# A change to a kernel

A Trainium2 kernel in raw Bass. Each change is traced through the code before it is run; then its result is given, and at the end why.

## The inputs

The reference program's inputs, by name, type and shape:

~~~text
x: float32 [50000, 128]
src: int32 [12500]
dst: int32 [12500]
edge_attr_128: float32 [12500, 128]
edge_attr_20: float32 [12500, 20]
edge_weight: float32 [12500]
L0_gnn_bn_weight: float32 [128]
L0_gnn_bn_bias: float32 [128]
L0_gnn_bn_mean: float32 [128]
L0_gnn_bn_var: float32 [128]
L0_gnn_t: float32 []
L0_gnn_W1: float32 [128, 256]
L0_gnn_b1: float32 [256]
L0_gnn_ln_weight: float32 [256]
L0_gnn_ln_bias: float32 [256]
L0_gnn_W2: float32 [256, 128]
L0_gnn_b2: float32 [128]
L1_gnn_w1: float32 [128, 128]
L1_gnn_b1: float32 [128]
L1_gnn_w2: float32 [128, 128]
L1_gnn_b2: float32 [128]
L1_gnn_gamma: float32 [128]
L1_gnn_beta: float32 [128]
L2_gnn_W_in2f: float32 [128, 128]
L2_gnn_W_f1: float32 [20, 128]
L2_gnn_b_f1: float32 [128]
L2_gnn_W_f2: float32 [128, 128]
L2_gnn_b_f2: float32 [128]
L2_gnn_W_o1: float32 [128, 128]
L2_gnn_b_o1: float32 [128]
L2_gnn_W_o2: float32 [128, 128]
L2_gnn_b_o2: float32 [128]
L3_gnn_W1l: float32 [128, 128]
L3_gnn_b1l: float32 [128]
L3_gnn_W1r: float32 [128, 128]
L3_gnn_W2l: float32 [128, 128]
L3_gnn_b2l: float32 [128]
L3_gnn_W2r: float32 [128, 128]
~~~

## The kernel

This version passes the check below. Parts that the changes do not touch are left out, as marked.

~~~python
import concourse.bass as bass
import numpy as np
from concourse import mybir
from contextlib import ExitStack
F32, BF16, I32 = mybir.dt.float32, mybir.dt.bfloat16, mybir.dt.int32
ALU, ACT, AX = mybir.AluOpType, mybir.ActivationFunctionType, mybir.AxisListType
N, E, D, RBF = 50000, 12500, 128, 20
P, R = 125, 4
G = P * R
NG, EG = N // G, E // G
SPLIT = 112
U = 4
# ... lines 13 to 25 left out
        self.slot = c % U
# ... lines 27 to 34 left out
def wait(eng, sem, at, per=1, late=0, base=0):
# ... lines 36 to 55 left out
def rows(table, at, base=0):
    ap = table[bass.ds(at.n * G + base, G), :] if not at.fixed() else table[at.n * G + base:at.n * G + base + G, :]
# ... lines 58 to 61 left out
class Kit:
    def __init__(self, nc):
        self.nc, self.taken = nc, []
    def sem(self, name):
        self.taken.append(self.nc.alloc_semaphore(name=name))
# ... lines 67 to 71 left out
def sem_list(K, name, n=U):
    return [K.sem(f"{name}{i}") for i in range(n)]
def setup(nc, K, I):
# ... lines 75 to 78 left out
    K.ident = keep("ident", [128, 128])
    K.eps, K.one, K.tiny = keep("eps", [128, 1]), keep("one", [128, 1]), keep("tiny", [128, 1])
    K.bn_sum, K.fold, K.bs, K.bo = keep("bn_sum", [128, 2]), keep("fold", [128, 8]), keep("bs", [128, 1]), keep("bo", [128, 1])
    K.spc, K.alone = keep("spc", [128, 128]), keep("alone", [128, 128])
    K.ones3 = keep("ones3", [128, 128], BF16)
    K.ones_all = K.ones3
    K.col = {n: i for i, n in enumerate(COLS)}
    K.cols = keep("cols", [128, len(COLS)])
    K.mats = keep("mats", [128, 1920])
    K.W1c, K.W2 = K.mats[:, 0:256], K.mats[:, 256:512].rearrange("p (h n) -> p h n", h=2)
    K.wi = {n: i for i, n in enumerate(WEIGHTS)}
    K.bo2_rows = K.mats[:, 1792:1920]
    K.wf1 = keep("wf1", [RBF, 128])
    K.bias, K.bias_y, K.bias_o = keep("bias", [128, 640], BF16), keep("bias_y", [128, 512], BF16), keep("bias_o", [128, 512], BF16)
    K.twice = keep("twice", [128, 128])
    K.same = keep("same", [128, E + 1], BF16)
    idx = keep("idx", [P, 3, EG, R], I32)
    K.src, K.dst, nxt = idx[:, 0], idx[:, 1], idx[:, 2]
    K.from_, K.first, K.of_h3, K.to_s, K.to_d, K.slot = [keep(n, [P, EG, R], I32) for n in
                                                         ("from_", "first_", "of_h3", "to_s", "to_d", "d_slot")]
    K.c = lambda n: K.cols[:, K.col[n]:K.col[n] + 1]
    K.W = lambda n: K.mats[:, 512 + 128 * K.wi[n]:640 + 128 * K.wi[n]]
    with ExitStack() as ctx:
# ... lines 102 to 110 left out
        with nc.Block() as block:
# ... lines 112 to 135 left out
            def _(pool):
# ... lines 137 to 141 left out
                nc.gpsimd.iota(K.slot[:, :, :], pattern=[[G, EG], [1, R]], base=N, channel_multiplier=R).then_inc(slots, 1)
# ... lines 143 to 145 left out
            def _(dve):
                chain = [0]
                def link(ins):
                    chain[0] += 1
                    ins.then_inc(made, 1)
                    dve.wait_ge(made, chain[0])
                link(nc.vector.memset(K.one[:, :], 1.0))
                link(nc.vector.memset(K.ones3[:, :], 1.0))
                dve.wait_ge(mats_in, 16)
                link(nc.vector.reduce_sum(mean[:, 0:1], K.W1c, AX.X))
                link(nc.vector.tensor_scalar(mean[:, 1:2], mean[:, 0:1], 1.0 / 256, None, ALU.mult))
                link(nc.vector.tensor_scalar(K.W1c, K.W1c, mean[:, 1:2], None, ALU.subtract))
                link(nc.vector.reduce_sum(mean2[:, 0:2], K.W2, AX.X))
                link(nc.vector.tensor_scalar(mean2[:, 2:4], mean2[:, 0:2], 1.0 / 128, None, ALU.mult))
                for h in range(2):
                    link(nc.vector.tensor_scalar(K.W2[:, h, :], K.W2[:, h, :], mean2[:, 2 + h:3 + h], None, ALU.subtract))
                dve.wait_ge(rows_in, 16)
                for a, b in ((0, 256), (256, 384)):
                    link(nc.vector.reduce_sum(mean[:, 0:1], rows_[:, a:b], AX.X))
                    link(nc.vector.tensor_scalar(mean[:, 1:2], mean[:, 0:1], 1.0 / (b - a), None, ALU.mult))
                    link(nc.vector.tensor_scalar(rows_[:, a:b], rows_[:, a:b], mean[:, 1:2], None, ALU.subtract))
                link(nc.vector.tensor_copy(part[0][:, :], rows_[:, :]))
                link(nc.vector.tensor_tensor(rest[0][:, :], rows_[:, :], part[0][:, :], ALU.subtract))
                link(nc.vector.tensor_copy(part[1][:, :], rest[0][:, :]))
                link(nc.vector.tensor_tensor(rest[1][:, :], rest[0][:, :], part[1][:, :], ALU.subtract))
                link(nc.vector.tensor_copy(part[2][:, :], rest[1][:, :]))
                dve.wait_ge(consts, 3)
                link(nc.vector.tensor_scalar(K.twice[:, :], K.ident[:, :], 2.0, -2.0 / 128, ALU.mult, ALU.add))
                link(nc.vector.tensor_scalar(K.bias[:, :], part[0][:, :], K.ident[:, 0:1], None, ALU.mult))
                for i in (1, 2):
                    link(nc.vector.scalar_tensor_tensor(out=K.bias[:, :], in0=part[i][:, :], scalar=K.ident[:, i:i + 1],
                                                        in1=K.bias[:, :], op0=ALU.mult, op1=ALU.add))
                nc.vector.memset(mean[:, 0:1], 0.0).then_inc(split, 1)
                dve.wait_ge(sq, 2)
                link(nc.vector.tensor_tensor(K.c("s0"), K.c("tmp"), K.c("bn_weight"), ALU.mult))
                link(nc.vector.tensor_tensor(K.c("o0"), K.c("s0"), K.c("bn_mean"), ALU.mult))
                link(nc.vector.tensor_tensor(K.c("o0"), K.c("bn_bias"), K.c("o0"), ALU.subtract))
                dve.wait_ge(idx_in, 16)
                link(nc.vector.tensor_tensor(fl[:, :, :], K.dst, nxt, ALU.is_equal))
                link(nc.vector.tensor_scalar(fl2[:, :, :], fl[:, :, :], float(NOWHERE), None, ALU.mult))
                link(nc.vector.tensor_tensor(K.to_d[:, :, :], K.dst, fl2[:, :, :], ALU.add))
def scatter_rows(nc, pool, table, idx, data, sem, limit):
    for g in range(EG):
        for r in range(R):
            pool.indirect_dma_start(out=table, out_offset=bass.IndirectOffsetOnAxis(ap=idx[:, g, r:r + 1], axis=0),
                                    in_=data(g, r), in_offset=None, bounds_check=limit,
                                    oob_is_err=False).then_inc(sem, 16)
def gather_rows(nc, pool, data, table, idx, sem, before=lambda g: None):
    for g in range(EG):
        before(g)
        for r in range(R):
            pool.indirect_dma_start(out=data(g, r), out_offset=None, in_=table,
                                    in_offset=bass.IndirectOffsetOnAxis(ap=idx[:, g, r:r + 1], axis=0)).then_inc(sem(g), 16)
def steps(n, stages):
    lag = max(s[0] for s in stages)
    for i in range(n + lag):
        for late, stage in stages:
            if 0 <= i - late < n:
                stage(i - late)
def past(eng, sem, t, per=1):
    if t >= 0:
        eng.wait_ge(sem, (t + 1) * per)
def past_slot(eng, sems, t, per):
    if t >= 0:
        eng.wait_ge(sems[t % len(sems)], (t // len(sems) + 1) * per)
def spread_cols(ap, n):
    return ap.rearrange("p (r o) -> p r o", o=1).to_broadcast([P, R, n])
def walk(seq, stages, ahead=6):
    lag = max(s[0] for s in stages)
    for i in range(-ahead, len(seq) + lag):
        for late, kind, stage in stages:
            q = i - late
            if 0 <= q < len(seq):
                if kind == "all":
                    stage(q)
                elif seq[q][0] == kind:
                    stage(q, seq[q][1])
def gen_all(nc, K):
    ctx = ExitStack()
    def sb(n, shape, dt=F32, k=2):
        return [ctx.enter_context(nc.sbuf_tensor(f"g_{n}{i}", shape, dt)) for i in range(k)]
    def sem(n):
        return K.sem(f"g_{n}")
# ... lines 229 to 236 stand in the diff
    for q, (kind, _) in enumerate(seq):
        if kind == "node":
            fills[q % NX] += 1
            landed[q] = 16 * fills[q % NX]
    with ctx:
        X = sb("x", [128, G], k=NX)
        HT, SQ, Z, ZT = sb("hT", [128, G]), sb("sq", [P, R, 256]), sb("z", [P, R, 256]), sb("zT", [128, 2, G])
        SQO = sb("sqo", [P, R, D])
        SS, LS, RS, SO, LO, RD = [sb(n, [P, R]) for n in ("ss", "ls", "rs", "so", "lo", "rd")]
        X1 = sb("x1", [P, R, D], k=U)
        zero = sb("zero", [P, R * D], k=1)[0]
        node = sb("node", [P, N // P], I32, k=1)[0]
        pen = sb("pen", [128, E], BF16, k=1)[0]
        dT = sb("dT", [128, CH + 1], I32)
        XS, XD, AT = sb("xs", [P, R, D], k=3), sb("xd", [P, R, D], k=3), sb("at", [128, G], k=3)
        HN, MS, LG, MX, DD, EX, ME, DEN, NUM, AG = (sb("hn", [128, G]), sb("ms", [128, G]), sb("lg", [128, G]), sb("mx", [128, G + 1]),
                                                    sb("dd", [128, 2, G]), sb("ex", [128, 2, G]), sb("me", [128, G]), sb("den", [128, G]),
                                                    sb("num", [128, G]), sb("ag", [128, G]))
        pY, pZ, pO, pE = K.ps[0:3], K.pairs[3], K.ps[3:5], K.ps[5]
        x_in, stored = sem_list(K, "g_xin", NX), sem_list(K, "g_stored")
        xs_in, xd_in, at_in, dT_in = sem_list(K, "g_xs", 3), sem_list(K, "g_xd", 3), sem_list(K, "g_at", 3), sem_list(K, "g_dT", 2)
        hid, y, sq, red, ls, rs, z, zT, zr, o, sqo, so, lo, rd, x1, zeroed, cleared = [sem(n) for n in (
            "hid", "y", "sq", "red", "ls", "rs", "z", "zT", "zr", "o", "sqo", "so", "lo", "rd", "x1", "zeroed", "cleared")]
        xsT, hn, xdT, xdc, m2, ms, lg, mx0, mx, c1, d1, d2, ex, me, den, num, lden, inv, ag, ha, same, pens = [sem(n) for n in (
            "xsT", "hn", "xdT", "xdc", "m2", "ms", "lg", "mx0", "mx", "c1", "d1", "d2", "ex", "me", "den", "num", "lden", "inv",
            "ag", "ha", "same", "pens")]
        noded, map_init, map_set, map_got = [sem(n) for n in ("noded", "map_init", "map_set", "map_got")]
        with nc.Block() as block:
            @block.gpsimd
            def _(pool):
                nc.gpsimd.iota(node[:, :], pattern=[[1, N // P]], base=0, channel_multiplier=N // P).then_inc(noded, 1)
                for g in range(EG):
                    past(pool, xsT, g - 3)
                    for r in range(R):
                        pool.indirect_dma_start(out=XS[g % 3][:, r, :], out_offset=None, in_=K.I["x"],
                                                in_offset=bass.IndirectOffsetOnAxis(ap=K.src[:, g, r:r + 1], axis=0)).then_inc(xs_in[g % 3], 16)
                    past(pool, xdT, g - 3)
# ... lines 274 to 283 stand in the diff
                def load(q, t):
                    past(sp, o, q - NX)
                    sp.dma_start(X[q % NX][:, :], K.I["xT"][128 * t:128 * t + 128, :]).then_inc(x_in[q % NX], 16)
                def attr(q, g):
                    past(sp, m2, g - 3)
                    sp.dma_start(AT[g % 3][:, :], K.I["aT"][128 * g:128 * g + 128, :]).then_inc(at_in[g % 3], 16)
                def store(q):
                    kind, t = seq[q]
                    base = G * t + (N if kind == "edge" else 0)
                    past(sp, x1, q)
                    move(sp, K.x1[base:base + G, :].rearrange("(p r) d -> p (r d)", p=P),
                         X1[q % U][:, :, :].rearrange("p r d -> p (r d)"), stored[q % U])
                def clear(q, t):
                    move(sp, K.acc[G * t:G * t + G, :].rearrange("(p r) d -> p (r d)", p=P), zero[:, :], cleared)
                def ids(i):
                    past(sp, same, i - 2)
                    sp.dma_start(dT[i % 2][:, :], K.I["dpad"][CH * i:CH * i + CH + 1, :].rearrange("e o -> o e").to_broadcast(
                        [128, CH + 1])).then_inc(dT_in[i % 2], 16)
                def ids_of(q, g):
                    if g % 5 == 0 and g // 5 + 1 < 5:
                        ids(g // 5 + 1)
                load(0, 0)
                load(1, 1)
                ids(0)
                sp.wait_ge(noded, 1)
                sp.dma_start(K.M.rearrange("(p n) o -> p (n o)", p=P), node[:, :]).then_inc(map_init, 16)
                sp.wait_ge(zeroed, 1)
                walk(seq, [(-3, "node", lambda q, t: t > 1 and load(q, t)), (-5, "edge", attr), (-5, "edge", ids_of),
                           (6, "all", store), (6, "node", clear)])
                move(sp, K.acc[N:N + G, :].rearrange("(p r) d -> p (r d)", p=P), zero[:, :], cleared)
                sp.wait_ge(cleared, 32 * NG + 32)
                for i in range(U):
                    sp.wait_ge(stored[i], 32 * ((len(seq) - i + U - 1) // U))
            @block.tensor
            def _(pe):
                def first(q, b):
                    kind, t = seq[q]
                    if b == 0:
                        past(pe, ha if kind == "edge" else hid, t if kind == "edge" else q)
                    past(pe, z, 2 * q + b - 3)
                    bank = pY[(2 * q + b) % 3]
                    nc.tensor.matmul(bank[0:P, :], K.ones_all[:, 0:P], K.bias_y[:, :], start=True, stop=False)
                    for j in range(2):
                        c = P * (2 * b + j)
                        m = nc.tensor.matmul(bank[0:P, 256 * j:256 * j + 256], HT[q % 2][:, c:c + P], K.W1c, start=False, stop=j == 1)
                    m.then_inc(y, 1)
                def turn_z(q):
                    past(pe, z, 2 * q + 1)
                    past(pe, zr, q - 1)
                    for h in range(2):
                        for j in range(R):
                            m = nc.tensor.transpose(pZ[:, 512 * h + P * j:512 * h + P * j + P], Z[q % 2][:, j, 128 * h:128 * h + 128],
                                                    K.ident[0:P, 0:P])
                    m.then_inc(zT, 1)
                def second(q):
                    past(pe, x1, q - 2)
                    nc.tensor.matmul(pO[q % 2][0:P, :], K.ones_all[:, 0:P], K.bias_o[:, :], start=True, stop=False)
                    for j in range(R):
                        nc.tensor.matmul(pO[q % 2][0:P, D * j:D * j + D], X[q % NX][:, P * j:P * j + P], K.twice[:, :], start=False, stop=False)
                    past(pe, zr, q)
                    for j in range(R):
                        for h in range(2):
                            m = nc.tensor.matmul(pO[q % 2][0:P, D * j:D * j + D], ZT[q % 2][:, h, P * j:P * j + P], K.W2[:, h, :],
                                                 start=False, stop=j == R - 1 and h == 1)
                    m.then_inc(o, 1)
                def turn_xs(q, g):
                    past_slot(pe, xs_in, g, 64)
                    past(pe, hn, g - 1)
                    past(pe, xdc, edge_before(q, 5) if edge_before(q, 5) is not None else -1)
                    for j in range(R):
                        m = nc.tensor.transpose(pE[:, P * j:P * j + P], XS[g % 3][:, j, :], K.ident[0:P, 0:P])
                    m.then_inc(xsT, 1)
                def turn_xd(q, g):
                    past_slot(pe, xd_in, g, 64)
                    past(pe, hn, head_before(q))
                    for j in range(R):
                        m = nc.tensor.transpose(pE[:, P * j:P * j + P], XD[g % 3][:, j, :], K.ident[0:P, 0:P])
                    m.then_inc(xdT, 1)
                def edge_before(q, ahead):
                    done = [seq[p][1] for p in range(len(seq)) if seq[p][0] == "edge" and p - 1 < q - ahead]
                    return done[-1] if done else None
                def head_before(q):
                    return [seq[p][1] for p in range(len(seq)) if seq[p][0] == "edge" and p - 5 <= q - 1][-1]
                walk(seq, [(4, "all", second), (-5, "edge", turn_xs), (-1, "edge", turn_xd), (1, "all", lambda q: first(q, 0)),
                           (1, "all", lambda q: first(q, 1)), (2, "all", turn_z)])
            @block.scalar
            def _(act):
                def hidden(q):
                    kind, t = seq[q]
                    if kind == "node":
                        act.wait_ge(x_in[q % NX], landed[q])
                    else:
                        past(act, xdc, t)
                    past(act, y, 2 * (q - 2) + 1)
                    nc.scalar.activation(HT[q % 2][:, :], X[q % NX][:, :], ACT.Relu, bias=K.c("o0"), scale=K.c("s0")).then_inc(hid, 1)
                def squares(q, b):
                    past(act, y, 2 * q + b)
                    past(act, red, q - 2)
                    nc.scalar.activation(SQ[q % 2][:, 2 * b:2 * b + 2, :].rearrange("p r d -> p (r d)"), pY[(2 * q + b) % 3][0:P, :],
                                         ACT.Square).then_inc(sq, 1)
                def log(q):
                    past(act, red, q)
                    past(act, rs, q - 2)
                    nc.scalar.activation(LS[q % 2][:, :], SS[q % 2][:, :], ACT.Ln, bias=K.eps[0:P, :], scale=1.0 / 256).then_inc(ls, 1)
                def root(q):
                    past(act, ls, q)
                    past(act, z, 2 * (q - 2) + 1)
                    nc.scalar.activation(RS[q % 2][:, :], LS[q % 2][:, :], ACT.Exp, scale=-0.5).then_inc(rs, 1)
                def relu(q):
                    past(act, zT, q)
                    past(act, o, q - 2)
                    for h in range(2):
                        a = nc.scalar.activation(ZT[q % 2][:, h, :], pZ[:, 512 * h:512 * h + G], ACT.Relu,
                                                 bias=K.c(f"c{h}"), scale=K.c(f"g{h}"))
                    a.then_inc(zr, 1)
                def squares_o(q):
                    past(act, o, q)
                    past(act, so, q - 2)
                    nc.scalar.activation(SQO[q % 2][:, :, :].rearrange("p r d -> p (r d)"), pO[q % 2][0:P, :], ACT.Square).then_inc(sqo, 1)
                def log_o(q):
                    past(act, so, q)
                    past(act, rd, q - 2)
                    nc.scalar.activation(LO[q % 2][:, :], SO[q % 2][:, :], ACT.Ln, bias=K.eps[0:P, :], scale=1.0 / 128).then_inc(lo, 1)
                def root_o(q):
                    past(act, lo, q)
                    past(act, x1, q - 2)
                    nc.scalar.activation(RD[q % 2][:, :], LO[q % 2][:, :], ACT.Exp, scale=-0.5).then_inc(rd, 1)
                def head(q, g):
                    past(act, xsT, g)
                    past(act, m2, g - 2)
                    nc.scalar.activation(HN[g % 2][:, :], pE[:, 0:G], ACT.Relu, bias=K.c("o0"), scale=K.c("s0")).then_inc(hn, 1)
                def own(q, g):
                    past(act, xdT, g)
                    past(act, o, q - NX)
                    nc.scalar.activation(X[q % NX][:, :], pE[:, 0:G], ACT.Copy).then_inc(xdc, 1)
                def logit(q, g):
                    past(act, ms, g)
                    past(act, d2, g - 2)
                    nc.scalar.activation(LG[g % 2][:, :], MS[g % 2][:, :], ACT.Copy, scale=K.c("t")).then_inc(lg, 1)
                def expo(q, g):
                    past(act, d2, g)
                    past(act, num, g - 2)
                    nc.scalar.activation(EX[g % 2][:, :, :], DD[g % 2][:, :, :], ACT.Exp).then_inc(ex, 1)
                def invert(q, g):
                    past(act, num, g)
                    past(act, ag, g - 2)
                    nc.scalar.activation(ME[g % 2][:, :], DEN[g % 2][:, :], ACT.Ln, bias=K.tiny[:, :]).then_inc(lden, 1)
                    past(act, lden, g)
                    nc.scalar.activation(ME[g % 2][:, :], ME[g % 2][:, :], ACT.Exp, scale=-1.0).then_inc(inv, 1)
                nc.scalar.preload_act_table_set("natural_log_exp_and_others")
                walk(seq, [(0, "edge", own), (0, "all", hidden), (4, "all", squares_o), (1, "all", lambda q: squares(q, 0)),
                           (1, "all", lambda q: squares(q, 1)), (2, "all", relu), (1, "all", log), (4, "all", log_o), (4, "all", root_o),
                           (1, "all", root), (-5, "edge", head), (-4, "edge", logit), (-3, "edge", expo), (-1, "edge", invert)])
            @block.vector
            def _(dve):
                def reduce(q):
                    past(dve, sq, 2 * q + 1)
# ... lines 441 to 516 left out
                walk(seq, [(0, "edge", join), (1, "all", reduce), (4, "all", reduce_o), (1, "all", lambda q: scale(q, 0)),
                           (1, "all", lambda q: scale(q, 1)), (4, "all", apply),
                           (-5, "edge", runs_of), (-4, "edge", message), (-3, "edge", maximum), (-2, "edge", sums), (-1, "edge", share)])
class Norm:
    def __init__(self, nc, K, name, ctx):
        self.nc, self.K = nc, K
# ... lines 523 to 558 left out
def cut(big, n, fixed, shift=0):
    return big[:, n * G + shift:n * G + G + shift] if fixed else big[:, bass.ds(n * G + shift, G)]
# ... lines 561 to 566 left out
def segment_heads(nc, K, name, QH, table, idx=None, mean=False, keep=None):
    ctx = ExitStack()
    with ctx:
# ... lines 570 to 574 left out
        T, S, CN = sb("t", [128, G]), sb("s", [128, G]), sb("cn", [128, G])
# ... lines 576 to 582 left out
        with nc.Block() as block:
            if idx is not None:
                @block.gpsimd
                def _(pool):
# ... lines 587 to 591 left out
                    for i in range(EG):
                        free(i)
                        for r in range(R):
                            pool.indirect_dma_start(out=X[i % U][:, r, :], out_offset=None, in_=table,
                                                    in_offset=bass.IndirectOffsetOnAxis(ap=idx[:, EG - 1 - i, r:r + 1], axis=0)).then_inc(got[i % U], 16)
            @block.sync
            def _(sp):
                def back(at):
                    return backward(at) if at.fixed() else sp.snap(backward(at))
                def part(tb, at, n):
                    ap = tb[n * G:n * G + G, :] if at.fixed() else tb[bass.ds(n * G, G), :]
# ... lines 603 to 634 left out
            def _(dve):
                def sums(at):
# ... lines 637 to 653 left out
                    src = S[i]
                    if mean:
# ... lines 656 to 662 left out
                        src = IV[i]
                    wait(dve, s, at)
                    nc.vector.scalar_tensor_tensor(out=cut(QH, n, at.fixed()), in0=cut(K.same, n, at.fixed()), scalar=0.5,
                                                   in1=src[:, :], op0=ALU.is_lt, op1=ALU.mult).then_inc(q, 1)
                IV = sb("iv", [128, G]) if mean else None
# ... lines 668 to 671 left out
class Spread:
    def __init__(self, nc, K, name, ctx, QH):
        self.nc, self.K, self.QH = nc, K, QH
        self.ag = [ctx.enter_context(nc.sbuf_tensor(f"{name}_ag{i}", [128, G], F32)) for i in range(2)]
# ... lines 676 to 678 left out
        wait(dve, self.done, at, late=1)
        wait(dve, used, at, late=2)
        before = 0.0 if at.fixed() and at.n == 0 else self.ag[1 - i][:, G - 1:G]
# ... lines 682 to 685 left out
def gin(nc, K, name, groups, base, agg=None):
    ctx = ExitStack()
    with ctx:
# ... lines 689 to 700 left out
        with nc.Block() as block:
            @block.sync
            def _(sp):
                def load(at):
                    if agg is None:
                        m = K.M[bass.ds(at.n * G, G), :] if not at.fixed() else K.M[at.n * G:at.n * G + G, :]
# ... lines 707 to 765 left out
            def _(dve):
# ... lines 767 to 771 left out
                def counted(at):
# ... lines 773 to 775 left out
                    if agg is None:
                        mask, limit = MK[at.slot][:, :].rearrange("f (p r) -> f r p", r=R), float(N)
# ... lines 778 to 795 left out
def bn_fold(nc, K):
# ... lines 797 to 800 left out
    n = 1.0 / N
# ... lines 802 to 885 left out
        wait(act, b, at, late=2)
        nc.scalar.activation(BT[at.slot % 2][:, :], pH[at.slot % 2][:, 0:G], ACT.Relu, bias=K.bo[:, :], scale=K.bs[:, :]).then_inc(bt, 1)
    return stage
def relu_transposes(nc, K, pe, groups, H, BT, pH, pB, xin, hT, bt, b, a, ahead=(), more=()):
    def there(at):
        wait_slot(pe, xin, at, per=64)
        wait(pe, bt, at, late=2)
# ... lines 893 to 897 left out
        wait(pe, a, at, late=len(pB))
# ... lines 899 to 902 left out
def nodes_alone(nc, K, out, side=None):
# ... lines 904 to 998 left out
def messages(nc, K, CR):
    ctx = ExitStack()
    with ctx:
# ... lines 1002 to 1018 left out
        with nc.Block() as block:
            @block.gpsimd
            def _(pool):
# ... lines 1022 to 1025 left out
                nc.gpsimd.iota(trash[:, :], pattern=[[P, R]], base=N, channel_multiplier=1,
# ... lines 1027 to 1115 left out
            def _(dve):
                def column(at):
# ... lines 1118 to 1120 left out
                    idx = K.src[:, EG - 1 - at.n, :]
# ... lines 1122 to 1268 left out
def sage_hidden(nc, K, name, x3, base, agg=None):
# ... lines 1270 to 1340 left out
def sage_out(nc, K, name, x3, base, out, idx, agg=None, turns=False):
    ctx = ExitStack()
    with ctx:
# ... lines 1344 to 1354 left out
        with nc.Block() as block:
            @block.gpsimd
            def _(pool):
                for i in range(EG):
# ... lines 1359 to 1361 left out
                    for r in range(R):
                        pool.indirect_dma_start(out=out, out_offset=bass.IndirectOffsetOnAxis(ap=idx[:, i, r:r + 1], axis=0),
                                                in_=OUT[i % U][:, r, :], in_offset=None, bounds_check=N - 1,
                                                oob_is_err=False).then_inc(sent[i % U], 16)
# ... lines 1366 to 1418 left out
def h3_rows(nc, K):
    a, b = K.sem("h3_a"), K.sem("h3_b")
    with ExitStack() as ctx:
        inside, diff = [ctx.enter_context(nc.sbuf_tensor(n, [P, EG, R], F32)) for n in ("in_d", "h3_diff")]
        with nc.Block() as block:
            @block.vector
            def _(dve):
                nc.vector.tensor_tensor(diff[:, :, :], K.from_[:, :, :], K.slot[:, :, :], ALU.subtract).then_inc(a, 1)
                nc.vector.tensor_scalar(inside[:, :, :], K.from_[:, :, :], N - 0.5, None, ALU.is_gt).then_inc(a, 1)
# ... lines 1428 to 1431 left out
                nc.vector.scalar_tensor_tensor(out=K.of_h3[:, :, :], in0=K.slot[:, :, :], scalar=float(N), in1=diff[:, :, :],
# ... lines 1433 to 1443 left out
def debug(nc, K, table, out):
# ... lines 1445 to 1448 left out
    with nc.Block() as block:
        @block.gpsimd
        def _(pool):
            pool.dma_start(out.rearrange("(p a) d -> p a d",p=P), table[0:N, :].rearrange("(p a) d -> p a d",p=P)).then_inc(done, 16)
            pool.dma_start(B[:, :, :, :].rearrange("p g r d -> p g (r d)"), table[N:N + E, :].rearrange("(g p r) d -> p g (r d)", p=P, r=R)).then_inc(d1, 16)
            pool.wait_ge(done, 16)
            pool.wait_ge(d1, 16)
            scatter_rows(nc, pool, out, K.to_d, lambda g, r: B[:, g, r, :], d2, N - 1)
            pool.wait_ge(d2, 16 * EG * R)
def program(nc, I, out):
    K = Kit(nc)
    K.I = I
    K.ctx = ExitStack()
    with K.ctx:
        K.pairs = [K.ctx.enter_context(nc.psum_tensor(f"banks{i}", [128, 1024], F32)) for i in range(4)]
        K.ps = [K.pairs[i // 2][:, 512 * (i % 2):512 * (i % 2) + 512] for i in range(8)]
        K.M = nc.dram_tensor("row_of", [N, 1], I32).ap()
        K.acc = nc.dram_tensor("acc", [N + G, D], F32).ap()
        K.x1 = nc.dram_tensor("x1", [N + E, D], F32).ap()
        K.h = nc.dram_tensor("h", [N + E, D], F32).ap()
        K.xs1, K.hs, K.x2d, K.x2s, K.ys, K.yd, K.x3s, K.x3d = [nc.dram_tensor(n, [E, D], F32).ap() for n in
            ("x1_of_src", "h_of_src", "x2_of_dst", "x2_of_src", "y_of_src", "y_of_dst", "x3_of_src", "x3_of_dst")]
        K.h3 = nc.dram_tensor("h3", [2 * E, D], F32).ap()
# ... lines 1472 to 1477 left out
        with ExitStack() as ctx:
            QH = ctx.enter_context(nc.sbuf_tensor("gin_heads", [128, E], F32))
            segment_heads(nc, K, "a1", QH, K.x1, idx=K.from_, keep=K.xs1)
# ... lines 1481 to 1483 left out
            gin(nc, K, "gin_d", EG, N, agg=QH)
# ... lines 1485 to 1489 left out
        gin_norm(nc, K, "x2d", EG, lambda at: rows(K.x1, at, N), lambda at: rows(K.h, at, N), lambda at: rows(K.x2d, at))
# ... lines 1491 to 1496 left out
        def accumulate(pool):
            for g in range(EG):
                if g:
                    pool.wait_ge(added, 16 * R * g)
                for r in range(R):
                    pool.indirect_dma_start(out=K.acc, out_offset=bass.IndirectOffsetOnAxis(ap=K.first[:, g, r:r + 1], axis=0),
                                            in_=CR[:, g, r * D:r * D + D], in_offset=None, compute_op=ALU.add).then_inc(added, 16)
            pool.wait_ge(added, 16 * EG * R)
            for i, (table, idx, keep) in enumerate([(K.h, K.from_, K.hs), (K.acc, K.src, K.ys), (K.acc, K.dst, K.yd)]):
                gather_rows(nc, pool, lambda g, r: CR[:, g, r * D:r * D + D], table, idx, lambda g: got_)
# ... lines 1507 to 1509 left out
        nodes_alone(nc, K, out, side=accumulate)
# ... lines 1511 to 1520 left out
        with ExitStack() as ctx:
# ... lines 1522 to 1530 left out
            sage_out(nc, K, "sod", K.x3d, E, out, K.to_d, agg=QH)
# ... lines 1532 to 1534 left out
def laid_out(inputs):
# ... lines 1536 to 1547 left out
    out = {
# ... lines 1549 to 1553 left out
        "cols": np.stack([a[k] if k else vec[n] for n, k in VECS], axis=1),
        "mats": np.concatenate(mats, axis=1),
        "brows": np.broadcast_to(np.concatenate(brows), (128, 640)),
        "idx": np.concatenate([by_slot(a["src"].astype(np.int32)), by_slot(dst), by_slot(np.concatenate([dst[1:], end]))], axis=1),
# ... lines 1558 to 1574 left out
~~~

## The check

Each version is built for the chip and then run in the instruction-level simulator with its race detector on. The run must end, and the outputs must be finite and agree with the reference within bounds. A version can fail by a data race, a semaphore race, a deadlock, NaN or inf, wrong values, a read of memory that it has not written, or a refusal by the build. The simulator fills memory that was never written with NaN and refuses most reads of bytes that still belong to an earlier tile.

## Change 1, to the kernel above

~~~diff
--- before.py
+++ after.py
@@ -229,8 +229,9 @@
     seq = []
     for t in range(NG):
         seq.append(("node", t))
-        if t >= 7 and t % 2 == 1 and (t - 7) // 2 < EG:
-            seq.append(("edge", (t - 7) // 2))
+        if t >= 6 and t % 4 == 2:
+            seq.append(("edge", t // 4 - 1))
+    seq.append(("edge", EG - 1))
     NX = 6
     fills = [0] * NX
     landed = {}
@@ -274,10 +275,19 @@
                     for r in range(R):
                         pool.indirect_dma_start(out=XD[g % 3][:, r, :], out_offset=None, in_=K.I["x"],
                                                 in_offset=bass.IndirectOffsetOnAxis(ap=K.dst[:, g, r:r + 1], axis=0)).then_inc(xd_in[g % 3], 16)
-                pool.wait_ge(map_init, 16)
-                scatter_rows(nc, pool, K.M, K.to_d, lambda g, r: K.slot[:, g, r:r + 1], map_set, N - 1)
-                pool.wait_ge(map_set, 16 * EG * R)
-                gather_rows(nc, pool, lambda g, r: K.from_[:, g, r:r + 1], K.M, K.src, lambda g: map_got)
+                    if g == 0:
+                        pool.wait_ge(map_init, 16)
+                    if g == 13:
+                        pool.wait_ge(map_set, 16 * EG * R)
+                    for h in range(2 * g, min(2 * g + 2, EG)):
+                        for r in range(R):
+                            pool.indirect_dma_start(out=K.M, out_offset=bass.IndirectOffsetOnAxis(ap=K.to_d[:, h, r:r + 1], axis=0),
+                                                    in_=K.slot[:, h, r:r + 1], in_offset=None, bounds_check=N - 1,
+                                                    oob_is_err=False).then_inc(map_set, 16)
+                    for h in range(max(0, 2 * g - 26), EG if g == EG - 1 else max(0, 2 * g - 24)):
+                        for r in range(R):
+                            pool.indirect_dma_start(out=K.from_[:, h, r:r + 1], out_offset=None, in_=K.M,
+                                                    in_offset=bass.IndirectOffsetOnAxis(ap=K.src[:, h, r:r + 1], axis=0)).then_inc(map_got, 16)
                 pool.wait_ge(map_got, 16 * EG * R)
             @block.sync
             def _(sp):
~~~

### Trace

1. The hunks, in order.
   - Hunk 1 rewrites `seq`: edges follow nodes with `t >= 6 and t % 4 == 2`, plus one final `("edge", EG - 1)`. This touches everything driven by `seq`: the X slots `q % NX`, `fills`, `landed`, the bank `pE`, and every edge stage.
   - Hunk 2 moves the `K.M` scatter and the `K.from_` gather into the pool loop over `g`. It touches `map_init`, `map_set`, `map_got`, `K.to_d`, `K.slot` and `K.src`.

2. The values of `seq`. NG = 100 and EG = 25.
   - t = 6 gives edge 0, t = 10 gives edge 1, and t = 98 gives edge 98 // 4 - 1 = 23. The appended entry is edge 24, so each edge appears once and the length is 125, as before.
   - Edge k stands at q = 7 + 5k for k = 0..23, with edge 23 at q = 122. Node 99 is at q = 123 and edge 24 at q = 124.
   - The spacing is therefore 5 everywhere except at the end, where it is 2. The old spacing was 3 throughout (q = 8 + 3k).

3. Is every scatter and gather still issued once?
   - The scatter takes h in `range(2 * g, min(2 * g + 2, EG))`: g = 0 gives 0 and 1, g = 6 gives 12 and 13, g = 12 gives 24, and g = 13 onward is empty. That is 100 DMAs, a total of 1600 on `map_set`.
   - The gather at g = 12 is `range(0, 0)`, at g = 13 is 0..1, at g = 18 is 10..11, and at g = 24 is `range(22, 25)`. All 25 groups are covered, giving 1600 on `map_got`.

4. Can the map waits pass early, or never?
   - `pool.wait_ge(map_set, 16 * EG * R)` at g == 13 asks for 1600, the sum of all increments, and no further one follows. The Trainium skill's DMA page says that only the full increment shows the data has landed. The total leaves no partial count that could satisfy it, so every scatter has landed before the first gather reads `K.M`.
   - `map_init` is waited before the first scatter at g = 0. Sync issues that DMA after `noded`, which the pool increments at its start. There is no cycle.
   - `K.from_` is complete only at the final `map_got` wait of 1600, which stays. `K.slot` is written by the iota in `setup`, and `K.to_d` by the vector there. This hunk closes.

5. Does the X ring still count correctly? Edge 0 uses slot 7 % 6 = 1 through `own`, which waits `past(act, o, q - NX)`, that is o of q = 1. Node loads also wait `o` of q - 6, and `landed[q]` follows per-slot fills from `seq`. Node 7 is at q = 8, slot 2, second fill, so it waits 32. This agrees with the load order.

6. `pE` is one bank shared by `turn_xs` (PE trip i = q - 5) and `turn_xd` (i = q - 1), read by `head` (ACT i = q - 5) and `own` (ACT i = q). Is each overwrite ordered after the previous read at spacing 5?
   - For k = 0, q = 7: `turn_xs` 0 is at i = 2 and `turn_xd` 0 at i = 6. The latter waits `hn` of `head_before(7)`, p <= 11, which is edge 0. That closes the head read.
   - `turn_xs` 1 is at i = 7. `edge_before(12, 5)` takes p < 8, which is edge 0, so it waits `xdc` 0. That closes the own read.
   - Could that wait hang? `own` 0 is the first stage in ACT's trip 7, and needs `xdT` 0 from PE trip 6 and o of q = 1 from PE trip 5. ACT's earlier trips ask only for PE work through trip 6. No cycle.
   - The middle edge k = 12 (q = 67) repeats the pattern.

7. The tail, with edge 22 at 117, edge 23 at 122 and edge 24 at 124. The order on PE:
   - i = 116: `turn_xd` 22.
   - i = 117: `turn_xs` 23, waiting `xdc` 22 and `hn` 22.
   - i = 119: `turn_xs` 24, `edge_before(124, 5)` takes p < 120, edge 22; it also waits `hn` 23.
   - i = 121: `turn_xd` 23, `head_before(122)` takes p <= 126, so it waits `hn` 24.
   - i = 123: `turn_xd` 24, `past(pe, hn, head_before(q))` again gives `hn` 24.
   So two `turn_xd` calls write `pE` back to back with no `turn_xs` between them.

8. What orders `turn_xd` 24 after `own` 23 has read `pE`? `own` 23 is the first ACT stage of trip 122.
   - The direct waits of `turn_xd` 24 are `xd_in`, fed by a pool gather whose `xdT` wait is for edge 21, and `hn` 24, produced in ACT trip 119. Neither includes `own` 23.
   - Indirect, PE trip 122: `first(121)` waits `hid` 121 (ACT trip 121) and z up to 2·121 + 1 - 3 = 240, the first half of q = 120. `turn_z(120)` waits z 241 and `zr` 119 (`relu` of q = 119, ACT trip 121). z of q = 120 is vector trip 121.
   - Indirect, PE trip 123 before `turn_xd`: `second(119)` waits x1 117 (vector trip 121) and `zr` 119.
   - `first(122, 0)` waits `ha` 23, which would follow the edge's later work, but the walk list places it after `turn_xd` in trip 123.
   All the ACT work PE has waited for lies in trip 121 or earlier, while `own` 23 opens trip 122.

9. Was the pair closed in the old order? There edge 23 was at q = 77 and edge 24 at q = 80. `turn_xd` 24 ran in PE trip 79, after `first(77, 0)` in trip 78, whose `ha` 23 wait follows the edge's `own`. The shorter final spacing removes that cover.

10. The effect: four transposes into `pE[:, 0:500]` against the ACT Copy of `pE[:, 0:G]`, same bank and same quadrants. The Trainium skill's PSUM page says that a TensorE write and a ScalarE read on one bank × quadrant collide and are not arbitrated by the hardware.

11. Remaining places: `ids_of` fires at g = 0, 5, 10 and 15, loading blocks 1..4, and `attr` waits `m2` g - 3. Both count by g, not by spacing. The `stored` totals use `len(seq)` = 125, unchanged. Most of the vector stages are left out, and nothing rests on them.

12. Weighing: the interleaved map traffic is correctly gated by its totals. The reordered sequence puts the last two edges 2 apart, leaving the `pE` overwrite by `turn_xd` 24 unordered against `own` 23. That missing order holds on every schedule, though the corrupted value would depend on timing. No hang or refusal was found to come first. The forecast is a data race on the `pE` bank.

Verdict before the run: it fails with a data race (chance of passing: 6 in 100).

### Result

The version failed with a data race.

~~~text
PsumBankConflict: PSUM bank conflict (core 0): Activation READ(banks2) and the earlier PE WRITE(banks2) both use PSUM bank 5, partitions 0-31, and nothing orders them: the earlier instruction is PE instruction #3460 and engine Activation is only synchronized with PE instructions through #3416.
Prior Instruction I-6695 :  PE Matmult out=[dt.float32@banks2_set+887:[[1024, 128], [1, 125]]] in=[dt.float32@ident_set:[[128, 125], [1, 125]], dt.float32@g_xd0_set+384:[[512, 125], [1, 128]]] start_tensor_calc=True stop_tensor_calc=True is_transpose=True tile_size=(128, 128) tile_position=(0, 0)  update:S[g_xdT]++1
Current Instruction I-10591 : ACT Activation wait:S[g_o]>=117 out=[dt.float32@g_x2_set:[[500, 128], [1, 500]]] in=[dt.float32@banks2_set+512:[[1024, 128], [1, 500]], 0, 1, 0] func=ActivationFunctionType.Copy  update:S[g_xdc]++1
~~~

## Trying a fix

Step 8 found it. Activation's `wait:S[g_o]>=117` with `g_x2` identifies `own` 23 at q = 122; PE #3460, reading `g_xd0` at offset 384, is the last transpose of `turn_xd` 24. The printed #3416 leaves them unordered. `turn_xd` itself needs the missing `xdc` g - 1 wait.

~~~diff
--- before.py
+++ after.py
@@ -367,4 +367,5 @@
                     past_slot(pe, xd_in, g, 64)
                     past(pe, hn, head_before(q))
+                    past(pe, xdc, g - 1)
                     for j in range(R):
                         m = nc.tensor.transpose(pE[:, P * j:P * j + P], XD[g % 3][:, j, :], K.ident[0:P, 0:P])
~~~

`turn_xd` 24 now waits for `xdc` 24, the completion of `own` 23. That copy needs `xdT` 23 from PE trip 121 and `o` 116 from trip 120, both before the new wait in trip 123, so no cycle appears. Earlier edges already receive this wait through `turn_xs`. No count or space changes. The remaining risk is a hidden fault in the left-out vector stages, whose last two edges now stand 2 apart; they likely count by g. Chance of passing: 87 in 100.

The patched version passed the check.

The run confirms that the added `xdc` wait closes the `pE` conflict and that no further fault stops the check; the patched version was not run on a chip. It cures the fault: PE gives up overlapping `turn_xd` 24 with `own` 23, and the whole change stays. For earlier edges the wait adds nothing new. The forecast's remark that the left-out vector stages likely count by g is a guess; the pass agrees with it without showing those lines.

## Why change 1 failed

The deciding rule comes from the message and from the Trainium skill's PSUM page: a TensorE write and a ScalarE read on one bank × quadrant collide unarbitrated. Before the change, the wider final spacing put a `ha` wait ahead of the last `turn_xd`. A chip could be harmed too: if they overlap it gets an error and wrong data, and a transpose landing first replaces `own`'s input (not run).

The trace in hindsight. Step 8 decided it. One remark is false: step 11 says that nothing rests on the left-out vector stages, but steps 8 and 9 rest on them for what `ha` follows, and step 8 also for what the vector engine waits for before it raises `z` and `x1`. That `ha` 23 follows `own` 23 is presumably set in the vector block's unprinted `join`; the passing kernel's result fits it. The result settles step 10's conflict for the simulator. The failing run left the map gating of steps 3 and 4 only partly tested; the patched version passed with those lines unchanged.

To carry over. When the order of work items in a software pipeline changes, recheck wherever the spacing changed, an irregular end included, that every overwrite of a shared buffer is still ordered after its last reader, directly or through other waits, since a wait met earlier in program order may have been supplied only by the old spacing.
